# A change to a kernel

A Trainium2 kernel in raw Bass. Each change is traced through the code before it is run; then its result is given, and at the end why.

## The inputs

From the reference program:

~~~python
kernel_name = 'mk_xattn_ffn_d1_seqx_r2_3bbf11'
~~~

The reference program's inputs, by name, type and shape:

~~~text
x: float32 [8, 512, 512]
ctx_1024: float32 [8, 512, 512]
mask_BxS2_bf1: bool [8, 512]
L0_xattn_Wq: float32 [512, 512]
L0_xattn_bq: float32 [512]
L0_xattn_Wk: float32 [512, 512]
L0_xattn_bk: float32 [512]
L0_xattn_Wv: float32 [512, 512]
L0_xattn_bv: float32 [512]
L0_xattn_Wo: float32 [512, 512]
L0_xattn_bo: float32 [512]
L0_ffn_Ws: float32 [512, 8]
L0_ffn_bs: float32 [8]
L0_ffn_W1: float32 [8, 512, 2048]
L0_ffn_b1: float32 [8, 2048]
L0_ffn_W2: float32 [8, 2048, 512]
L0_ffn_b2: float32 [8, 512]
~~~

## The kernel

This version passes the check below. Parts that the changes do not touch are left out, as marked.

~~~python
import itertools
from contextlib import ExitStack
import concourse.bass as bass
from concourse import mybir
F32 = mybir.dt.float32
F32R = mybir.dt.float32r
BF16 = mybir.dt.bfloat16
F16 = mybir.dt.float16
I32 = mybir.dt.int32
U8 = mybir.dt.uint8
ALU = mybir.AluOpType
ACT = mybir.ActivationFunctionType
AX = mybir.AxisListType
P = 128
QUAD = 32
BANK = 512
MASKED = 2.0 ** 100
B, S, D = 8, 512, 512
H, DH = 16, 32
E, F = 8, 2048
N = B * S
# ... lines 22 to 25 left out
NT = N // P
HG = P // DH
GB = H // HG
NG = B * GB
NGEN = 8
# ... lines 31 to 47 left out
    def wait_ge(self, sem, value):
        if self.passed.get(id(sem), 0) < value:
            self.engine.wait_ge(sem, value)
            self.passed[id(sem)] = value
# ... lines 52 to 55 left out
        self.after, self.line = after, line
# ... lines 57 to 61 left out
        self.parts = {}
        self.lines = {}
    def add(self, engine, step, at, after=(), line=None, takes=None, frees=None, cost=None):
        line = (engine, line or step[0])
        part = Part(engine, step, at + LAG.get(line, 0), cost or COST[engine][step[0]], after, line, takes, frees)
# ... lines 67 to 142 left out
        self.steps = []
# ... lines 144 to 358 left out
def attention_agenda():
# ... lines 360 to 365 left out
    slots = [("wo", c) for c in range(DC)]
# ... lines 367 to 402 left out
        i, before = g - 2, (g - 2) % GB
# ... lines 404 to 517 left out
def attention_moe_kernel(nc, x, ctx_T, mask, Wq, bq, Wk, bk, Wv, bv, Wo, bo,
# ... lines 519 to 526 left out
    with ExitStack() as top:
        def sem(name):
            return top.enter_context(nc.semaphore(name))
        def sb(scope, name, shape, dt=F32):
            return scope.enter_context(nc.sbuf_tensor(name, shape, dt))
        ps_gen = [top.enter_context(nc.psum_tensor(f"ps_gen{i}", [P, BANK], F32)) for i in range(NGEN)]
        ident = sb(top, "ident", [P, P])
        probs = sb(top, "probs", [P, NT, E])
# ... lines 535 to 554 left out
        ws_sb = sb(p1, "ws_sb", [P, DC, QUAD])
        by_row = sb(p1, "by_row", [P, P], F32R)
        bs_b = sb(p1, "bs_b", [P, E])
# ... lines 558 to 575 left out
        max_rows = [by_row[n * QUAD:n * QUAD + HG * TB, :] for n in range(2)]
        p1.close()
        FB = 2 * P
        NPIECE = F // FB
        NF = F // P
        TT = K // P
        PIECES = E * NPIECE
# ... lines 583 to 591 stand in the diff
        w2_raw = [sb(p3, f"w2_raw{i}", [P, 2, D]) for i in range(NR)]
        w1s = [[sb(p3, f"w1_{k}{i}", [P, DC, FB], F32R) for k in ("hi", "lo")] for i in range(NR)]
        w2s = [[sb(p3, f"w2_{k}{i}", [P, 2, D], F32R) for k in ("hi", "lo")] for i in range(NR)]
        b1_cols = sb(p3, "b1_cols", [P, P])
        ones_h = sb(p3, "ones_h", [P, P], BF16)
        tri = sb(p3, "tri", [P, P], BF16)
        after = sb(p3, "after", [P, P], BF16)
# ... lines 599 to 608 stand in the diff
        b2_b = [sb(p3, f"b2_b{i}", [P, D]) for i in range(2)]
        gel_tail = [[sb(p3, f"gel_tail_{k}{i}", [P, K], F32R) for k in ("hi", "lo")] for i in range(2)]
        b2_scaled = [sb(p3, f"b2_scaled{i}", [P, D]) for i in range(TT)]
        y_sb = [sb(p3, f"y_sb{i}", [P, D]) for i in range(TT)]
        y_out = [sb(p3, f"y_out{i}", [P, D]) for i in range(TT)]
        rows = [sb(p3, f"rows{i}", [P, D]) for i in range(TT)]
        blk = [sb(p3, f"blk{i}", [P, B_N, P]) for i in range(2)]
        idx = sb(p3, "idx", [P, E, TT], I32)
        idx_part = sb(p3, "idx_part", [P, E, B_N], I32)
        prob_of = sb(p3, "prob_of", [P, 2 * TT, E])
        turned = [sb(p3, f"turned{i}", [P, DC, P]) for i in range(2)]
        thr = sb(p3, "thr", [P, E], I32)
        cand = sb(p3, "cand", [P, 24], I32)
        cnt = sb(p3, "cnt", [P, 24])
        okc = sb(p3, "okc", [P, 24])
        ind = sb(p3, "ind", [P, 576], BF16)
        marks = sb(p3, "marks", [P, E, 2, NT], BF16)
        totals = sb(p3, "totals", [P, 3 * P], BF16)
        ranked = sb(p3, "ranked", [P, 6, 2, NT])
        slot_i = sb(p3, "slot_i", [P, E, NT], I32)
        low_i = sb(p3, "low_i", [P, E, NT], I32)
        high_i = sb(p3, "high_i", [P, E, NT], I32)
        low_h = sb(p3, "low_h", [P, E, NT], F16)
        high_h = sb(p3, "high_h", [P, E, NT], F16)
        hot_a = sb(p3, "hot_a", [P, NT * 2 * A_N], F16)
        hot_b = sb(p3, "hot_b", [P, NT * 2 * B_N], F16)
# ... lines 635 to 638 left out
        ps_den, ps_first = ps_gen[NGEN - 2], ps_gen[NGEN - 1]
# ... lines 640 to 674 left out
        s_tables, s_offsets, s_sel = sem("s_tables"), sem("s_offsets"), sem("s_sel")
        s_asked, s_counted = sem("s_asked"), sem("s_counted")
        s_marked, s_totalled, s_totals, s_ranked = sem("s_marked"), sem("s_totalled"), sem("s_totals"), sem("s_ranked")
        s_hot, s_listed, s_idx = sem("s_hot"), sem("s_listed"), sem("s_idx")
# ... lines 679 to 693 left out
        def full(*key):
            i, _, fill = agenda.bank[key]
            return s_full[i], fill + 1
        def drained(*key):
            i, use, _ = agenda.bank[key]
            return s_drained[i], use + 1
        def free(*key):
            i, use, _ = agenda.bank[key]
# ... lines 702 to 740 left out
        def hnT_of(n):
            return hnT if n < NT - TB else v_sb[:, n - (NT - TB), :].rearrange("p (c t) -> p c t", c=DC)
        def wide_rt(t):
            return t[:, :].rearrange("p (t a) -> p t a", a=1).to_broadcast([P, TB, E])
# ... lines 745 to 747 left out
        def pick(w, part, h):
            return qst[2][:, 2 * "kq".index(w) + part, h * P:(h + 1) * P]
# ... lines 750 to 758 left out
        def kept(w, g, part):
            return qk_rows["qk".index(w), g % 2, part]
        def kept_rows(w, g, part):
            return kept(w, g, part).rearrange("(h d) s -> d h s", d=DH)
        x1_stored = [(s_x1_store[i], 16 * agenda.residuals[i]) for i in range(NX)]
        hn_stored = [(s_hn_store[i], 16 * agenda.residuals[i]) for i in range(NX)] + [(s_probs_store, 16 * B)]
        projections_done = [full("proj", "q", NG - 1), full("proj", "k", NG - 1), full("v", B - 1, TB - 1)]
# ... lines 766 to 776 stand in the diff
            return TT + ex * (TT + NQ)
        def turned_of(ex, r):
            if ex == 0:
# ... lines 780 to 794 left out
        order = [(ex, j) for ex in range(E) for j in range(NF)]
# ... lines 796 to 799 left out
        def three(psum, pairs, e):
            n = len(pairs)
            for i, ((wh, wl), (mh, ml)) in enumerate(pairs):
                e.matmul(psum, lhsT=wh, rhs=mh, start=(i == 0), stop=False)
                e.matmul(psum, lhsT=wh, rhs=ml, start=False, stop=False)
                last = e.matmul(psum, lhsT=wl, rhs=mh, start=False, stop=(i == n - 1))
            return last
        def sync_program(e):
# ... lines 808 to 817 left out
            def load_b2(ex):
# ... lines 819 to 821 left out
                e.dma_start(b2_b[k][:, :], b2[ex:ex + 1, :].to_broadcast([P, D])).then_inc(s_b2[k], 16)
            for kind, *at in agenda.order["sync"]:
                if kind == "first":
                    what, t = at
                    src = (x_tok if what == "x" else ctx_T[0])[t * P:(t + 1) * P, :]
                    e.dma_start(tile_in(what, 0, t), src).then_inc(s_first_in[what][t], 16)
                elif kind == "small":
                    e.dma_start(ws_sb[:, :, 0:E], Ws.rearrange("(c p) n -> p c n", p=P)).then_inc(s_small_in, 16)
                    e.dma_start(bs_b[:, :], bs.rearrange("(a n) -> a n", a=1).to_broadcast([P, E])).then_inc(s_small_in, 16)
                    e.dma_start(bo_b[:, :], bo.rearrange("(a n) -> a n", a=1).to_broadcast([P, D])).then_inc(s_small_in, 16)
# ... lines 832 to 858 left out
                elif kind == "mask_row":
# ... lines 860 to 865 left out
                    src = raw(mask_rows[b:b + 1, :]).rearrange("p (a n) -> p a n", a=1).to_broadcast([1, HG, S])
                    e.dma_start(raw(kst[k][ROW_MASK:ROW_MASK + 1, :, :]), src).then_inc(s_mask_row[k], 16)
# ... lines 868 to 916 left out
                elif kind == "choice_out":
# ... lines 918 to 920 left out
                    e.dma_start(dst, probs[:, b * TB:(b + 1) * TB, :]).then_inc(s_probs_store, 16)
            on.wait_ge(s_asked, 1)
# ... lines 923 to 929 left out
        def gpsimd_program(e):
# ... lines 931 to 936 left out
            def slot_free(key):
# ... lines 938 to 948 left out
                else:
                    on.wait_ge(*full("route", *at))
                    on.wait_ge(s_hn_store[residual_slot(*at)], 16 * agenda.residual_no[tuple(at)])
            e.memset(ident[:, :], 0.0).then_inc(s_ident, 1)
            on.wait_ge(s_ident, 1)
            e.affine_select(out=ident[:, :], in_=ident[:, :], compare_op=ALU.not_equal, fill=1.0, base=0,
                            pattern=[[-1, P]], channel_multiplier=1).then_inc(s_ident, 1)
            e.memset(half[:, :], -0.5).then_inc(s_ident, 1)
            for kind, *at in agenda.order["pool"]:
# ... lines 958 to 980 left out
                elif kind == "small":
                    on.wait_ge(s_ones_rows[0], 2)
                    e.memset(ws_sb[:, :, E:QUAD], 0.0).then_inc(s_ws0, 1)
                elif kind == "load":
# ... lines 985 to 987 left out
                    src = (x_tok if what == "x" else ctx_T.rearrange("b d s -> (b d) s"))[(b * TB + t) * P:(b * TB + t + 1) * P, :]
                    e.dma_start(tile_in(what, b, t), src).then_inc(s_x_in[agenda.slot[key]], 16)
# ... lines 990 to 1007 left out
                elif kind == "recip":
# ... lines 1009 to 1013 left out
                    e.tensor_copy(rden_wide[:, :, :].rearrange("p t (h d) -> p t h d", d=DH),
                                  rden[:, :].rearrange("p (h t d) -> p t h d", t=TB, d=1).to_broadcast([P, TB, HG, DH])
# ... lines 1016 to 1024 left out
                elif kind == "tables":
                    for s, value in projections_done:
                        on.wait_ge(s, value)
                    n = 0
                    def made(instruction):
                        nonlocal n
# ... lines 1031 to 1040 stand in the diff
                    made(e.memset(ones_h[:, :], 1.0))
                    made(e.affine_select(out=tri[:, :], in_=ones_h[:, :], compare_op=ALU.is_ge, fill=0.0,
                                         base=0, pattern=[[1, P]], channel_multiplier=-1))
                    made(e.memset(after[:, :], 0.0))
                    for n4 in range(4):
                        c = slice(n4 * NT, (n4 + 1) * NT)
                        made(e.affine_select(out=after[c, c], in_=ones_h[c, c], compare_op=ALU.is_gt, fill=0.0,
                                             base=0, pattern=[[1, NT]], channel_multiplier=-1))
                    for n2 in range(2):
                        made(e.memset(after[2 * n2 * NT:(2 * n2 + 1) * NT, (2 * n2 + 1) * NT:(2 * n2 + 2) * NT], 1.0))
                    assert n == TABLES
            def gather(ex):
# ... lines 1053 to 1059 left out
                else:
                    if ex >= 3:
                        on.wait_ge(s_tr, TT * (ex - 1))
                    for n in range(B_N):
# ... lines 1064 to 1074 left out
            for ex in range(E):
# ... lines 1076 to 1090 left out
                if ex == E - 2:
                    for tt in range(TT):
                        on.wait_ge(s_idx, idx_done(E - 1))
                        on.wait_ge(s_y, TT * (E - 1))
                        for other in range(TT):
                            on.wait_ge(s_add[other], 16 * (E - 1))
                        e.indirect_dma_start(y_sb[tt][:, :], None, out_tok,
                                             bass.IndirectOffsetOnAxis(ap=idx[:, E - 1, tt:tt + 1], axis=0)).then_inc(s_sum_in[tt], 16)
            for tt in range(TT):
                on.wait_ge(s_add[tt], 16 * E)
        def scalar_program(e):
            on = Waiter(e)
            for kind, *at in agenda.order["act"]:
# ... lines 1104 to 1125 left out
                elif kind == "proj" and at[2] == DC - 1:
                    w, g, _ = at
# ... lines 1128 to 1147 left out
                elif kind == "sum":
                    g, h, t = at
                    c = slice(h * TB + t, h * TB + t + 1)
                    psum = ps("max", g, h, t)
# ... lines 1152 to 1201 left out
            def rows_hi(ex, tt):
                r = ex * TT + tt
                on.wait_ge(s_tr, r + 1)
                if ex >= 2:
                    on.wait_ge(s_up, NF * (ex - 1))
                e.activation(hT[ex % 2][0][:, :, tt * P:(tt + 1) * P], turned_of(ex, r), ACT.Copy).then_inc(s_hT_hi, 1)
# ... lines 1208 to 1218 left out
            for tt in range(TT):
                rows_hi(0, tt)
            gelu(0)
            for i, (ex, j) in enumerate(order):
# ... lines 1223 to 1229 left out
                if j == NF - 1 and ex < E - 1:
                    on.wait_ge(*prob_landed(ex))
                    for tt in range(TT):
                        on.wait_ge(s_yb, TT * ex + tt + 1)
# ... lines 1234 to 1241 stand in the diff
                turn, i = agenda.ln_turn[key], stat_slot(key)
                e.bn_stats(stat[i][:, :], src).then_inc(s_ln, 1)
                on.wait_ge(s_ln, 3 * turn + 1)
# ... lines 1245 to 1251 left out
            for kind, *at in agenda.order["dve"]:
# ... lines 1253 to 1259 left out
                elif kind == "turn_lo":
                    b, t = at
                    hi, lo = xT
                    cols = slice(t * P, (t + 1) * P)
# ... lines 1264 to 1271 left out
                elif kind == "tables":
                    on.wait_ge(s_tables, TABLES)
# ... lines 1274 to 1292 left out
                elif kind == "bias":
# ... lines 1294 to 1298 left out
                    e.tensor_tensor(bias_q[:, :, :], bias_cols[:, 0:DC].rearrange("p (b c) -> p b c", b=1).to_broadcast([P, B, DC]),
                                    keep[:, :].rearrange("p (b c) -> p b c", c=1).to_broadcast([P, B, DC]), ALU.mult).then_inc(s_any, 1)
# ... lines 1301 to 1397 left out
                elif kind == "x1_norm":
# ... lines 1399 to 1403 left out
                    else:
                        if t < TB - 2:
                            on.wait_ge(s_av, NPAIR * NG)
                        else:
                            on.wait_ge(*full("back", b - 1, TB - 1))
                            on.wait_ge(s_x1, NT)
                        on.wait_ge(s_x1_kept, t + 1)
                        normalise(("x1", b, t), ps("out", b, t)[:, :], drained_sem("out", b, t), hn_tile(b, t))
                elif kind == "back":
# ... lines 1413 to 1415 left out
                    parts = ps("back", b, t)[:, 0:P].rearrange("p (c w) -> p w c", w=QUAD)[:, 0:E, :]
                    e.reduce_sum(probs[:, n, :], parts, AX.X).then_inc(drained_sem("back", b, t), 1)
                    on.wait_ge(*drained("back", b, t))
                    e.tensor_tensor(probs[:, n, :], probs[:, n, :], bs_b[:, :], ALU.add).then_inc(s_lg, 1)
# ... lines 1420 to 1426 left out
                elif kind == "choice":
                    b, = at
                    v = probs[:, b * TB:(b + 1) * TB, :]
# ... lines 1430 to 1435 left out
            n_sel = 0
            def mark():
                nonlocal n_sel
                n_sel += 1
                return s_sel, 1
            def start_search():
                e.memset(thr[:, :], 0).then_inc(*mark())
            def ask(group, k):
                ne, nc_ = len(group), 1 << BITS[group]
                if k == 0:
                    e.memset(cnt[:, :], float(K)).then_inc(*mark())
                cand_v = cand[:, 0:ne * nc_].rearrange("p (e j) -> p e j", j=nc_)
                ind_v = ind[:, 0:NT * ne * (nc_ - 1)].rearrange("p (t e j) -> p t e j", e=ne, j=nc_ - 1)
                on.wait_ge(s_offsets, 2)
                on.wait_ge(s_sel, n_sel)
                e.tensor_tensor(cand_v, offsets[group][:, k:k + 1, :].to_broadcast([P, ne, nc_]),
# ... lines 1452 to 1461 stand in the diff
                    e.tensor_tensor(ind[:, 0:NT // 2 * n], ind[:, 0:NT // 2 * n], ind[:, NT // 2 * n:NT * n], ALU.add).then_inc(*mark())
                    on.wait_ge(s_sel, n_sel)
                    e.tensor_tensor(ind[:, 0:NT // 4 * n], ind[:, 0:NT // 4 * n], ind[:, NT // 4 * n:NT // 2 * n], ALU.add).then_inc(s_asked, 1)
            def answer(group, k):
                ne, nc_ = len(group), 1 << BITS[group]
# ... lines 1467 to 1473 stand in the diff
                e.scalar_tensor_tensor(okc_v, cnt_v, float(K), cand_v.bitcast(F32), ALU.is_ge, ALU.mult).then_inc(*mark())
                on.wait_ge(s_sel, n_sel)
                e.reduce_max(thr[:, group[0]:group[0] + ne].bitcast(F32), okc_v, AX.X).then_inc(*mark())
            def mark_chosen(group):
                ne, e0 = len(group), group[0]
                wide_thr = thr[:, e0:e0 + ne].bitcast(F32).rearrange("p (e a) -> p e a", a=1).to_broadcast([P, ne, NT])
                mine = probs[:, :, e0:e0 + ne].rearrange("p t e -> p e t")
                on.wait_ge(s_sel, n_sel)
# ... lines 1482 to 1495 stand in the diff
                on.wait_ge(s_sel, n_sel)
                e.tensor_single_scalar(low_i[:, c, :], slot_i[:, c, :], A_N - 1, ALU.bitwise_and).then_inc(*mark())
                t_low = n_sel
                e.tensor_single_scalar(high_i[:, c, :], slot_i[:, c, :], 5, ALU.arith_shift_right).then_inc(*mark())
                t_high = n_sel
                on.wait_ge(s_sel, t_low)
                e.tensor_copy(low_h[:, c, :], low_i[:, c, :]).then_inc(*mark())
                on.wait_ge(s_sel, t_high)
                e.tensor_copy(high_h[:, c, :], high_i[:, c, :]).then_inc(*mark())
            def hot_view(tile, ne, width):
                return tile[:, 0:NT * ne * width].rearrange("p (t e a) -> p t e a", e=ne, a=width)
            def hot_low(exps):
                ne, e0 = len(exps), exps[0]
                on.wait_ge(s_listed, listed_before(exps))
                on.wait_ge(s_sel, n_sel)
                e.tensor_tensor(hot_view(hot_a, ne, A_N),
                                low_h[:, e0:e0 + ne, :].rearrange("p e (t a) -> p t e a", a=1).to_broadcast([P, NT, ne, A_N]),
                                dig_a[:, :].rearrange("p (t e a) -> p t e a", t=1, e=1).to_broadcast([P, NT, ne, A_N]),
                                ALU.is_equal).then_inc(*mark())
# ... lines 1515 to 1520 stand in the diff
                                ALU.is_equal).then_inc(*mark())
                on.wait_ge(s_sel, n_sel)
                e.tensor_tensor(hot_view(hot_b, ne, B_N), hot_view(hot_b, ne, B_N),
                                tok[:, :].rearrange("p (t e a) -> p t e a", e=1, a=1).to_broadcast([P, NT, ne, B_N]),
                                ALU.mult).then_inc(s_hot, 1)
            def write_idx(exps):
# ... lines 1527 to 1536 stand in the diff
                if round_at(i - 1) is not None:
                    answer(REST, round_at(i - 1))
                if round_at(i) is not None:
                    ask(REST, round_at(i))
                if i == MARK_AT:
                    mark_chosen(REST)
                if i == MARK_AT + 1:
                    keep_totals(REST)
                if i == MARK_AT + 2:
# ... lines 1546 to 1559 stand in the diff
                answer(FIRST, k)
            mark_chosen(FIRST)
            keep_totals(FIRST)
            slots(FIRST)
# ... lines 1564 to 1569 stand in the diff
                on.wait_ge(s_blk[ex % 2], 16 * B_N * ((ex + 1) // 2))
                on.wait_ge(s_hT_lo, r - 1)
                e.transpose(turned[r % 2][:, :, :].rearrange("p c (a i) -> p a c i", i=QUAD),
                            blk[ex % 2][:, n * tt:n * (tt + 1), :].rearrange("p a (c d) -> p a c d", d=QUAD)).then_inc(s_tr, 1)
            def rows_lo(ex, tt):
                r = ex * TT + tt
                cols = slice(tt * P, (tt + 1) * P)
                on.wait_ge(s_hT_hi, r + 1)
                if ex >= 2:
                    on.wait_ge(s_up, NF * (ex - 1))
                hi, lo = hT[ex % 2]
                e.tensor_tensor(lo[:, :, cols], turned_of(ex, r), raw(hi[:, :, cols]), ALU.subtract).then_inc(s_hT_lo, 1)
# ... lines 1582 to 1602 left out
                e.tensor_tensor(w1s[n][1][:, :, :], w1_raw[n][:, :, :], raw(w1s[n][0][:, :, :]), ALU.subtract).then_inc(s_split_early, 1)
            def early_w2_lo(n):
                on.wait_ge(s_split_act, 2 * n + 2)
                e.tensor_tensor(w2s[n][1][:, :, :], w2_raw[n][:, :, :], raw(w2s[n][0][:, :, :]), ALU.subtract).then_inc(s_split_early, 1)
# ... lines 1607 to 1621 stand in the diff
                        on.wait_ge(*prob_landed(ex))
                        on.wait_ge(s_sum_b2, tt + 1)
                        on.wait_ge(s_add[tt], 16 * ex)
                        e.scalar_tensor_tensor(y_out[tt][:, :], ps_y[tt], prob(ex, tt), b2_scaled[tt][:, :],
                                               ALU.mult, ALU.add).then_inc(s_yb, 1)
                elif j == NF - 1:
                    on.wait_ge(s_b2[ex % 2], 16 * (ex // 2 + 1))
                    for tt in range(TT):
                        if tt < TT - 1:
                            on.wait_ge(s_y_full, (TT - 1) * ex + tt + 1)
                        else:
                            on.wait_ge(s_down, NF * (ex + 1))
# ... lines 1634 to 1637 left out
                if BODY - TT <= i < BODY:
                    tt = i - (BODY - TT)
                    on.wait_ge(s_b2_scaled, tt + 1)
                    on.wait_ge(s_sum_in[tt], 16)
# ... lines 1642 to 1651 stand in the diff
            for kind, *at in agenda.order["pe"]:
                if kind == "turn":
                    b, t = at
                    psum, tile = ps("turn", b, t), tile_in("x", b, t)
                    on.wait_ge(*free("turn", b, t))
                    on.wait_ge(s_norm_x, b * TB + t + 1)
                    for c in range(DC):
                        last = e.transpose(psum[:, c * P:(c + 1) * P], tile[:, c * P:(c + 1) * P], ident[:, :])
                    last.then_inc(full_sem("turn", b, t), 1)
# ... lines 1661 to 1668 left out
                elif kind == "v":
                    b, t = at
                    cols = slice(t * P, (t + 1) * P)
# ... lines 1672 to 1677 left out
                elif kind == "proj":
# ... lines 1679 to 1681 left out
                    psum = ps("proj", w, g)[:, :]
                    src = xT if w == "q" else cT
# ... lines 1684 to 1696 left out
                    last = e.matmul(psum, lhsT=wl, rhs=src[0][:, i, :], start=False, stop=(i == DC - 1))
                    if i == DC - 1:
                        last.then_inc(full_sem("proj", w, g), 1)
# ... lines 1700 to 1727 left out
                elif kind == "rden":
# ... lines 1729 to 1731 left out
                    for t in range(TB):
                        last = e.transpose(ps("rden", g)[:, t * P:(t + 1) * P], rden_wide[:, t, :], ident[:, :])
                    last.then_inc(full_sem("rden", g), 1)
# ... lines 1735 to 1741 left out
                elif kind == "att":
# ... lines 1743 to 1749 left out
                    for kt, h in itertools.product(tiles, range(HG)):
                        last = e.matmul(ps("att", g)[h * DH:(h + 1) * DH, :], lhsT=v_sb[:, kt, (c4 * HG + h) * DH:(c4 * HG + h + 1) * DH],
                                        rhs=p_ring[((g * KT + kt) * HG + h) % NP_][:, :], start=(kt == 0), stop=(kt == KT - 1))
                    last.then_inc(s_av, 1)
                elif kind in ("outa", "osum", "out"):
# ... lines 1755 to 1763 left out
                    for c in range(first, stop):
# ... lines 1765 to 1767 left out
                        last = e.matmul(ps(*key)[:, :], lhsT=ol, rhs=w_hi["o"][:, c, :], start=False, stop=(c in (GB // 2 - 1, GB - 1)))
# ... lines 1769 to 1771 left out
                    else:
                        last.then_inc(full_sem(*key), 1)
                elif kind == "route":
# ... lines 1775 to 1778 left out
                    for c in range(DC):
                        last = e.transpose(ps("route", b, t)[:, c * P:(c + 1) * P], tile[:, c * P:(c + 1) * P], ident[:, :])
                    last.then_inc(full_sem("route", b, t), 1)
                elif kind == "logits":
# ... lines 1783 to 1788 left out
                    for c in range(DC):
                        last = e.matmul(ps("logits", b, t)[c * QUAD:(c + 1) * QUAD, 0:P], lhsT=ws_sb[:, c, :], rhs=own[:, c, :],
                                        start=True, stop=True)
                    last.then_inc(full_sem("logits", b, t), 1)
# ... lines 1793 to 1797 left out
            def count(group, k):
                ne, nc_ = len(group), 1 << BITS[group]
                part = NT // 4 * ne * (nc_ - 1)
# ... lines 1801 to 1830 stand in the diff
                a = hot_a[:, 0:NT * ne * A_N].rearrange("p (t m) -> p t m", t=NT)
                b = hot_b[:, 0:NT * ne * B_N].rearrange("p (t m) -> p t m", t=NT)
                on.wait_ge(s_hot, listed_before(exps) + 1)
# ... lines 1834 to 1840 stand in the diff
                    count(REST, round_at(i - 1))
                if i == MARK_AT + 1:
# ... lines 1843 to 1852 stand in the diff
                    keep_busy(4)
            total(FIRST)
# ... lines 1855 to 1861 stand in the diff
                    on.wait_ge(s_hT_lo, tt - 1)
                on.wait_ge(s_rows[tt], 16)
                for c in range(DC):
                    last = e.transpose(ps_tr[tt % 2][:, c * P:(c + 1) * P], rows[tt][:, c * P:(c + 1) * P], ident[:, :])
                last.then_inc(s_tr, 1)
            def up(m):
                ex, j = divmod(m, NF)
                n = m // 2
                w = w1s[n % NR]
                col = slice((j % 2) * P, (j % 2 + 1) * P)
# ... lines 1872 to 1878 left out
            def down_tile(m, tt):
                ex, j = divmod(m, NF)
# ... lines 1881 to 1883 left out
                c = slice(tt * P, (tt + 1) * P)
# ... lines 1885 to 1890 left out
                return e.matmul(ps_y[tt], lhsT=gl, rhs=wh, start=False, stop=(j == NF - 1))
            def down(m):
                ex, j = divmod(m, NF)
                for tt in range(TT):
                    last = down_tile(m, tt)
                    if j == NF - 1 and tt < TT - 1:
                        last.then_inc(s_y_full, 1)
                last.then_inc(s_down, 1)
            def up_half(m, n2, high):
                w = w1s[0]
                col = slice(m * P, (m + 1) * P)
                toks = slice(n2 * (K // 2), (n2 + 1) * (K // 2))
                psum = ps_up[m][:, toks]
                if high:
                    on.wait_ge(s_hT_hi, 2 * n2 + 2)
                    on.wait_ge(s_split_act, 1)
                    for c in range(DC):
                        e.matmul(psum, lhsT=w[0][:, c, col], rhs=hT[0][0][:, c, toks], start=(c == 0), stop=False)
                    return
                on.wait_ge(s_hT_lo, 2 * n2 + 2)
                for c in range(DC):
                    e.matmul(psum, lhsT=w[0][:, c, col], rhs=hT[0][1][:, c, toks], start=False, stop=False)
                on.wait_ge(*w1_split(0))
                for c in range(DC):
                    last = e.matmul(psum, lhsT=w[1][:, c, col], rhs=hT[0][0][:, c, toks], start=False, stop=(c == DC - 1))
                if n2 == 1:
# ... lines 1917 to 1922 stand in the diff
            turn_rows(3)
            up_half(1, 0, True)
            up_half(0, 0, False)
            up_half(1, 0, False)
# ... lines 1927 to 1945 stand in the diff
                sync_program(e)
            @block.gpsimd
            def _(e):
                gpsimd_program(e)
            @block.scalar
            def _(e):
                scalar_program(e)
            @block.vector
            def _(e):
                vector_program(e)
            @block.tensor
            def _(e):
# ... lines 1958 to 1961 left out
def kernel(**inputs):
# ... lines 1963 to 1967 left out
    for name in _INS:
# ... lines 1969 to 1978 left out
        args.append(nc.dram_tensor(f"in_{name}", a.shape, mybir.dt.from_np(a.dtype), kind="ExternalInput").ap())
# ... lines 1980 to 1984 left out
    mask_rows = nc.dram_tensor("mask_rows", inputs['mask_BxS2_bf1'].shape, F32R, kind="Internal").ap()
# ... lines 1986 to 1989 left out
~~~

## The check

Each version is built for the chip and then run in the instruction-level simulator with its race detector on. The run must end, and the outputs must be finite and agree with the reference within bounds. A version can fail by a data race, a semaphore race, a deadlock, NaN or inf, wrong values, a read of memory that it has not written, or a refusal by the build. The simulator fills memory that was never written with NaN and refuses most reads of bytes that still belong to an earlier tile. The race detector takes semaphore waits and drains, with what follows from them, as order. Queue order serves between TensorE's matmuls and transposes, except in the row-tile case below; on another engine it does not order a compute instruction's write after an earlier compute instruction's read, whatever the distance. It also counts as data races, when nothing orders them, two engines on one PSUM bank and 32-partition quadrant, reads included; two matmuls from different row tiles of one tiling mode into one bank and quadrant; and two Pool instructions in which different Q7 cores both read or both write the same 16 partitions, the cores being counted from each operand's start partition. A wait on an engine's compute instruction covers its earlier compute instructions. Most reads of SBUF or PSUM bytes last written under another tensor's name are refused, padding included.

## Change 1, to the kernel above

~~~diff
--- before.py
+++ after.py
@@ -583,9 +583,12 @@
         NR = 3
         A_N, B_N = QUAD, K // QUAD
         TOK0 = N // 2
-        FIRST, REST = (0, 1), tuple(range(2, E))
-        BITS = {FIRST: 3, REST: 2}
-        SHIFTS = {g: list(range(30 - BITS[g], -1, -BITS[g])) for g in (FIRST, REST)}
+        FIRST, SECOND, REST = (0,), (1,), tuple(range(2, E))
+        BITS = {FIRST: 4, SECOND: 4, REST: 2}
+        SHIFTS = {g: list(range(30 - BITS[g], -1, -BITS[g])) for g in (FIRST, SECOND, REST)}
+        for g in (FIRST, SECOND):
+            SHIFTS[g].append(0)
+        MARKS = 2 * NT
         p3 = ExitStack()
         sb(p3, "pad3", [P, 32])
         w1_raw = [sb(p3, f"w1_raw{i}", [P, DC, FB]) for i in range(NR)]
@@ -599,10 +602,12 @@
         tok = sb(p3, "tok", [P, NT], F16)
         dig_a = sb(p3, "dig_a", [P, A_N], F16)
         dig_b = sb(p3, "dig_b", [P, B_N], F16)
-        count_of = sb(p3, "count_of", [P, 8], I32)
+        count_of = sb(p3, "count_of", [P, 16], I32)
         shift_of = {g: sb(p3, f"shift_of{len(g)}", [P, len(SHIFTS[g])], I32) for g in (FIRST, REST)}
+        shift_of[SECOND] = shift_of[FIRST]
         sb(p3, "pad4", [P, 96])
         offsets = {g: sb(p3, f"offsets{len(g)}", [P, len(SHIFTS[g]), 1 << BITS[g]], I32) for g in (FIRST, REST)}
+        offsets[SECOND] = offsets[FIRST]
         hT = [[sb(p3, f"hT_{k}{i}", [P, DC, K], F32R) for k in ("hi", "lo")] for i in range(2)]
         gel = [sb(p3, f"gel{i}", [P, K]) for i in range(2)]
         gel_s = [[sb(p3, f"gel_{k}{i}", [P, K], F32R) for k in ("hi", "lo")] for i in range(2)]
@@ -766,11 +771,23 @@
         def round_at(i):
             return i - 2 if 2 <= i < 2 + len(SHIFTS[REST]) else None
         MARK_AT = 2 + len(SHIFTS[REST])
-        HOT_AT = {0: (1,), MARK_AT + 3: (2, 3), MARK_AT + 7: (4, 5), MARK_AT + 11: (6, 7)}
+        HOT_AT = {MARK_AT + 3: (2, 3), MARK_AT + 7: (4, 5), MARK_AT + 11: (6, 7)}
         def rounds_before(group):
-            return 0 if group == FIRST else len(SHIFTS[FIRST])
-        def pairs_of(group):
-            return [(e0, e0 + 1) for e0 in group[::2]]
+            return sum(len(SHIFTS[g]) for g in (FIRST, SECOND, REST)[:(FIRST, SECOND, REST).index(group)])
+        def asked_before(group):
+            return {FIRST: 0, SECOND: 2 * rounds_before(SECOND), REST: 2 * rounds_before(REST)}[group]
+        def nth(group):
+            return (FIRST, SECOND, REST).index(group) + 1
+        def units_of(group):
+            return [group] if len(group) == 1 else [(e0, e0 + 1) for e0 in group[::2]]
+        def columns(group, n):
+            w = MARKS * len(units_of(group)[0])
+            return slice(n * w, (n + 1) * w)
+        def search_bank(group):
+            return ps_first if group == SECOND else ps_den
+        def count_bank(group, k):
+            return ps_gen[5] if group == SECOND and k < BEFORE else search_bank(group)
+        BEFORE = 3
         def listed_before(exps):
             return {0: 0, 1: 1, 2: 2, 4: 3, 6: 4}[exps[0]]
         def idx_done(ex):
@@ -1031,10 +1048,11 @@
                         n += 1
                         instruction.then_inc(s_tables, 1)
                         on.wait_ge(s_tables, n)
-                    made(e.iota(count_of[:, :], pattern=[[1, 8]], base=0, channel_multiplier=0))
-                    for group in (FIRST, REST):
-                        made(e.iota(shift_of[group][:, :], pattern=[[-BITS[group], len(SHIFTS[group])]], base=SHIFTS[group][0],
-                                    channel_multiplier=0))
+                    made(e.iota(count_of[:, :], pattern=[[1, 16]], base=0, channel_multiplier=0))
+                    made(e.iota(shift_of[REST][:, :], pattern=[[-BITS[REST], len(SHIFTS[REST])]], base=SHIFTS[REST][0], channel_multiplier=0))
+                    steps = len(SHIFTS[FIRST]) - 1
+                    made(e.iota(shift_of[FIRST][:, 0:steps], pattern=[[-BITS[FIRST], steps]], base=SHIFTS[FIRST][0], channel_multiplier=0))
+                    made(e.memset(shift_of[FIRST][:, steps:steps + 1], SHIFTS[FIRST][steps]))
                     made(e.iota(tok[:, :], pattern=[[P, NT]], base=-TOK0, channel_multiplier=1, allow_small_or_imprecise_dtypes=True))
                     made(e.iota(dig_a[:, :], pattern=[[1, A_N]], base=0, channel_multiplier=0, allow_small_or_imprecise_dtypes=True))
                     made(e.iota(dig_b[:, :], pattern=[[1, B_N]], base=0, channel_multiplier=0, allow_small_or_imprecise_dtypes=True))
@@ -1234,8 +1252,8 @@
                         if ex > 0:
                             on.wait_ge(s_add[tt], 16 * ex)
                         e.activation(y_out[tt][:, :], y_sb[tt][:, :], ACT.Copy, scale=prob(ex, tt)).then_inc(s_y, 1)
-                if ex + 1 < E and NF - 6 <= j < NF - 2:
-                    rows_hi(ex + 1, j - (NF - 6))
+                if ex + 1 < E and NF - 5 <= j < NF - 1:
+                    rows_hi(ex + 1, j - (NF - 5))
         def vector_program(e):
             on = Waiter(e)
             def statistics(key, src):
@@ -1452,10 +1470,13 @@
                                 thr[:, group[0]:group[0] + ne].rearrange("p (e a) -> p e a", a=1).to_broadcast([P, ne, nc_]),
                                 ALU.bitwise_or).then_inc(*mark())
                 on.wait_ge(s_sel, n_sel)
-                e.tensor_tensor(ind_v, probs[:, :, group[0]:group[0] + ne].rearrange("p t (e a) -> p t e a", a=1)
-                                .to_broadcast([P, NT, ne, nc_ - 1]),
-                                cand_v.bitcast(F32)[:, :, 1:nc_].rearrange("p (a e) j -> p a e j", a=1)
-                                .to_broadcast([P, NT, ne, nc_ - 1]), ALU.is_ge).then_inc(*(mark() if group == REST else (s_asked, 1)))
+                halves = 1 if group == REST else 2
+                for n in range(halves):
+                    ts = slice(n * NT // halves, (n + 1) * NT // halves)
+                    size = [P, NT // halves, ne, nc_ - 1]
+                    e.tensor_tensor(ind_v[:, ts, :, :], probs[:, ts, group[0]:group[0] + ne].rearrange("p t (e a) -> p t e a", a=1).to_broadcast(size),
+                                    cand_v.bitcast(F32)[:, :, 1:nc_].rearrange("p (a e) j -> p a e j", a=1).to_broadcast(size), ALU.is_ge
+                                    ).then_inc(*(mark() if group == REST else (s_asked, 1)))
                 if group == REST:
                     n = ne * (nc_ - 1)
                     on.wait_ge(s_sel, n_sel)
@@ -1467,7 +1488,7 @@
                 cand_v = cand[:, 0:ne * nc_].rearrange("p (e j) -> p e j", j=nc_)
                 cnt_v = cnt[:, 0:ne * nc_].rearrange("p (e j) -> p e j", j=nc_)
                 okc_v = okc[:, 0:ne * nc_].rearrange("p (e j) -> p e j", j=nc_)
-                part = ps_den[:, 0:NT // 4 * ne * (nc_ - 1)].rearrange("p (t e j) -> p e j t", e=ne, j=nc_ - 1)
+                part = count_bank(group, k)[:, 0:NT // 4 * ne * (nc_ - 1)].rearrange("p (t e j) -> p e j t", e=ne, j=nc_ - 1)
                 on.wait_ge(s_counted, rounds_before(group) + k + 1)
                 e.reduce_sum(cnt_v[:, :, 1:nc_], part, AX.X).then_inc(*mark())
                 on.wait_ge(s_sel, n_sel)
@@ -1482,14 +1503,15 @@
                 e.tensor_tensor(marks[:, e0:e0 + ne, 0, :], mine, wide_thr, ALU.is_gt).then_inc(*mark())
                 e.tensor_tensor(marks[:, e0:e0 + ne, 1, :], mine, wide_thr, ALU.is_equal).then_inc(s_marked, 1)
             def keep_totals(group):
-                n = len(pairs_of(group)) * P
-                on.wait_ge(s_totalled, 1 if group == FIRST else 2)
-                e.tensor_copy(totals[:, 0:n], ps_first[:, 0:n] if group == FIRST else ps_den[:, 0:n]).then_inc(s_totals, 1)
+                n = len(units_of(group)) * P
+                rows_ = MARKS * len(units_of(group)[0])
+                on.wait_ge(s_totalled, nth(group))
+                e.tensor_copy(totals[0:rows_, 0:n], (ps_den if group == REST else ps_first)[0:rows_, 0:n]).then_inc(s_totals, 1)
             def slots(group):
                 ne, e0 = len(group), group[0]
                 c = slice(e0, e0 + ne)
-                rank = ps_den[:, 0:ne * 2 * NT].rearrange("p (e m t) -> p e m t", m=2, t=NT)
-                on.wait_ge(s_ranked, 1 if group == FIRST else 2)
+                rank = search_bank(group)[:, 0:ne * 2 * NT].rearrange("p (e m t) -> p e m t", m=2, t=NT)
+                on.wait_ge(s_ranked, nth(group))
                 e.tensor_tensor(ranked[:, 0:ne, :, :], rank, marks[:, c, :, :], ALU.mult).then_inc(*mark())
                 on.wait_ge(s_sel, n_sel)
                 e.scalar_tensor_tensor(slot_i[:, c, :], ranked[:, 0:ne, 0, :], -1.0, ranked[:, 0:ne, 1, :], ALU.add, ALU.add).then_inc(*mark())
@@ -1515,6 +1537,7 @@
             def hot_high(exps):
                 ne, e0 = len(exps), exps[0]
                 on.wait_ge(s_listed, listed_before(exps))
+                on.wait_ge(s_sel, n_sel)
                 e.tensor_tensor(hot_view(hot_b, ne, B_N),
                                 high_h[:, e0:e0 + ne, :].rearrange("p e (t a) -> p t e a", a=1).to_broadcast([P, NT, ne, B_N]),
                                 dig_b[:, :].rearrange("p (t e a) -> p t e a", t=1, e=1).to_broadcast([P, NT, ne, B_N]),
@@ -1527,10 +1550,10 @@
                 on.wait_ge(s_listed, listed_before(exps) + 1)
                 for n, ex in enumerate(exps):
                     for r in range(P // QUAD):
-                        src = ps_den[n * A_N:(n + 1) * A_N, n * B_N + r:(n + 1) * B_N:P // QUAD]
+                        src = search_bank(exps)[n * A_N:(n + 1) * A_N, n * B_N + r:(n + 1) * B_N:P // QUAD]
                         e.tensor_scalar(idx[r * QUAD:(r + 1) * QUAD, ex, :], src, float(TOK0), None, ALU.add).then_inc(s_idx, 1)
                     for q in range(NQ if ex > 0 else 0):
-                        src = ps_den[n * A_N:(n + 1) * A_N, n * B_N:(n + 1) * B_N]
+                        src = search_bank(exps)[n * A_N:(n + 1) * A_N, n * B_N:(n + 1) * B_N]
                         e.tensor_scalar(idx_part[q * QUAD:(q + 1) * QUAD, ex, :], src, float(NQ), float(NQ * TOK0 + q), ALU.mult, ALU.add
                                         ).then_inc(s_idx, 1)
             def route_beside(i):
@@ -1546,14 +1569,30 @@
                     slots(REST)
                 if i in HOT_AT:
                     hot_low(HOT_AT[i])
-                    if i == 0:
-                        hot_high(HOT_AT[i])
-                if i > 0 and i - 1 in HOT_AT and i > 1:
+                if i - 1 in HOT_AT:
                     hot_high(HOT_AT[i - 1])
+                if i - 2 in HOT_AT:
+                    write_idx(HOT_AT[i - 2])
+            def second_before(i):
+                if i in (1, 2):
+                    answer(SECOND, BEFORE + 2 * i)
                 if i == 1:
-                    write_idx(HOT_AT[0])
-                if i > 2 and i - 2 in HOT_AT:
-                    write_idx(HOT_AT[i - 2])
+                    ask(SECOND, BEFORE + 3)
+                if i == 2:
+                    mark_chosen(SECOND)
+                if i == 3:
+                    slots(SECOND)
+                    hot_high((1,))
+                if i == 4:
+                    write_idx((1,))
+            def second_behind(i):
+                if i in (0, 1):
+                    answer(SECOND, BEFORE + 2 * i + 1)
+                    ask(SECOND, BEFORE + 2 * i + 2)
+                if i == 2:
+                    keep_totals(SECOND)
+                if i == 3:
+                    hot_low((1,))
             start_search()
             for k in range(len(SHIFTS[FIRST])):
                 ask(FIRST, k)
@@ -1564,6 +1603,10 @@
             hot_low((0,))
             hot_high((0,))
             write_idx((0,))
+            ask(SECOND, 0)
+            for k in range(2):
+                answer(SECOND, k)
+                ask(SECOND, k + 1)
             def turn_blocks(ex, tt):
                 r = ex * TT + tt
                 n = P // QUAD
@@ -1607,15 +1650,21 @@
             rows_lo(0, 0)
             rows_lo(0, 1)
             early_w1_lo(0)
+            answer(SECOND, 2)
+            ask(SECOND, 3)
             rows_lo(0, 2)
             rows_lo(0, 3)
             early_w2_lo(0)
+            answer(SECOND, 3)
+            ask(SECOND, 4)
             early_w1_lo(1)
             early_w2_lo(1)
             gelu_lo(0)
             for i, (ex, j) in enumerate(order):
+                second_before(i)
                 if i + 1 < len(order):
                     gelu_lo(i + 1)
+                second_behind(i)
                 if i == len(order) - 1:
                     for tt in range(TT):
                         on.wait_ge(s_tail, tt + 1)
@@ -1642,10 +1691,10 @@
                     e.tensor_tensor(b2_scaled[tt][:, :], b2_scaled[tt][:, :], y_sb[tt][:, :], ALU.add).then_inc(s_sum_b2, 1)
                 if j % 2 == 1 and i // 2 + EARLY < PIECES:
                     split_piece(i // 2 + EARLY)
-                if ex + 1 < E and NF - 7 <= j < NF - 3:
-                    turn_blocks(ex + 1, j - (NF - 7))
                 if ex + 1 < E and NF - 6 <= j < NF - 2:
-                    rows_lo(ex + 1, j - (NF - 6))
+                    turn_blocks(ex + 1, j - (NF - 6))
+                if ex + 1 < E and NF - 5 <= j < NF - 1:
+                    rows_lo(ex + 1, j - (NF - 5))
         def tensor_program(e):
             on = Waiter(e)
             on.wait_ge(s_ident, 2)
@@ -1801,30 +1850,32 @@
                 for i in range(NGEN):
                     on.wait_ge(s_drained[i], agenda.bank_uses[i])
                 on.wait_ge(s_tables, TABLES)
-                on.wait_ge(s_asked, rounds_before(group) + k + 1)
                 parts = 1 if group == REST else 4
                 for n in range(parts):
-                    last = e.matmul(ps_den[:, 0:part], lhsT=ones_h[:, :], rhs=ind[:, n * part:(n + 1) * part], start=(n == 0), stop=(n == parts - 1))
+                    on.wait_ge(s_asked, asked_before(group) + (k + 1 if group == REST else 2 * k + 1 + n // 2))
+                    last = e.matmul(count_bank(group, k)[:, 0:part], lhsT=ones_h[:, :], rhs=ind[:, n * part:(n + 1) * part], start=(n == 0), stop=(n == parts - 1))
                 last.then_inc(s_counted, 1)
             def keep_busy(n, psum=ps_gen[2]):
                 on.wait_ge(s_drained[2], agenda.bank_uses[2])
                 on.wait_ge(s_split_act, 1)
                 for _ in range(n):
                     e.matmul(psum[:, :], lhsT=w1s[0][0][:, 0, 0:P], rhs=w1s[0][0][:, 0:2, :], start=True, stop=True)
-            def pair_marks(e0):
-                return marks[:, e0:e0 + 2, :, :].rearrange("p e m t -> p (e m t)")
+            def marks_of(unit):
+                return marks[:, unit[0]:unit[0] + len(unit), :, :].rearrange("p e m t -> p (e m t)")
             def total(group):
-                psum = ps_first if group == FIRST else ps_den
-                on.wait_ge(s_marked, 1 if group == FIRST else 2)
-                for n, (e0, _) in enumerate(pairs_of(group)):
-                    last = e.matmul(psum[:, n * P:(n + 1) * P], lhsT=pair_marks(e0), rhs=ones_h[:, :], start=True, stop=True)
+                psum = ps_den if group == REST else ps_first
+                on.wait_ge(s_marked, nth(group))
+                for n, unit in enumerate(units_of(group)):
+                    last = e.matmul(psum[0:MARKS * len(unit), n * P:(n + 1) * P], lhsT=marks_of(unit), rhs=ones_h[:, :], start=True, stop=True)
                 last.then_inc(s_totalled, 1)
             def rank_all(group):
-                on.wait_ge(s_totals, 1 if group == FIRST else 2)
-                for n, (e0, _) in enumerate(pairs_of(group)):
-                    c = slice(n * P, (n + 1) * P)
-                    e.matmul(ps_den[:, c], lhsT=tri[:, :], rhs=pair_marks(e0), start=True, stop=False)
-                    last = e.matmul(ps_den[:, c], lhsT=totals[:, c], rhs=after[:, :], start=False, stop=True)
+                on.wait_ge(s_totals, nth(group))
+                psum = search_bank(group)
+                for n, unit in enumerate(units_of(group)):
+                    w = MARKS * len(unit)
+                    c = columns(group, n)
+                    e.matmul(psum[:, c], lhsT=tri[:, :], rhs=marks_of(unit), start=True, stop=False)
+                    last = e.matmul(psum[:, c], lhsT=totals[0:w, n * P:(n + 1) * P], rhs=after[0:w, 0:w], start=False, stop=True)
                 last.then_inc(s_ranked, 1)
             def list_slots(exps):
                 ne = len(exps)
@@ -1834,7 +1885,7 @@
                 if exps == (1,):
                     on.wait_ge(s_hT_lo, TT)
                 for t in range(NT):
-                    last = e.matmul(ps_den[0:ne * A_N, 0:ne * B_N], lhsT=a[:, t, :], rhs=b[:, t, :], start=(t == 0), stop=(t == NT - 1))
+                    last = e.matmul(search_bank(exps)[0:ne * A_N, 0:ne * B_N], lhsT=a[:, t, :], rhs=b[:, t, :], start=(t == 0), stop=(t == NT - 1))
                 last.then_inc(s_listed, 1)
             def route_beside(i):
                 if round_at(i - 1) is not None:
@@ -1843,10 +1894,20 @@
                     total(REST)
                 if i == MARK_AT + 2:
                     rank_all(REST)
-                if i == 1:
-                    list_slots(HOT_AT[0])
-                if i > 2 and i - 2 in HOT_AT:
+                if i - 2 in HOT_AT:
                     list_slots(HOT_AT[i - 2])
+            def second_before(i):
+                if i in (0, 1):
+                    count(SECOND, BEFORE + 2 * i + 1)
+                if i == 2:
+                    total(SECOND)
+            def second_behind(i):
+                if i in (0, 1):
+                    count(SECOND, BEFORE + 2 * i + 2)
+                if i == 2:
+                    rank_all(SECOND)
+                if i == 3:
+                    list_slots((1,))
             for k in range(len(SHIFTS[FIRST])):
                 count(FIRST, k)
                 if k > 1:
@@ -1855,7 +1916,11 @@
             rank_all(FIRST)
             keep_busy(12)
             list_slots((0,))
-            keep_busy(12)
+            keep_busy(2)
+            count(SECOND, 0)
+            keep_busy(4)
+            count(SECOND, 1)
+            keep_busy(4)
             def turn_rows(tt):
                 on.wait_ge(s_idx, idx_done(0))
                 if tt >= 2:
@@ -1917,6 +1982,8 @@
                     last.then_inc(s_up, 1)
             for tt in range(3):
                 turn_rows(tt)
+                if tt == 2:
+                    count(SECOND, 2)
                 if tt < 2:
                     keep_busy(2, ps_up[1])
             up_half(0, 0, True)
@@ -1927,19 +1994,22 @@
             for m in range(2):
                 up_half(m, 1, True)
                 up_half(m, 1, False)
+            count(SECOND, 3)
             up(2)
             for i, (ex, j) in enumerate(order[:BODY]):
                 if i > 1:
                     up(i + 1)
                 route_beside(i)
+                second_before(i)
                 down(i)
+                second_behind(i)
             for m in range(BODY + 1, len(order)):
                 up(m)
             for tt in range(TT):
                 for m in range(BODY, len(order)):
                     last = down_tile(m, tt)
                 last.then_inc(s_tail, 1)
-        TABLES = 15
+        TABLES = 16
         with nc.Block() as block:
             @block.sync
             def _(e):
~~~

### Trace

1. Hunks in order.
- Constants: groups FIRST (0,), SECOND (1,) and REST; BITS 4, 4, 2; a final shift of 0 appended; MARKS = 64.
- SBUF: `count_of` goes to 16 columns; `shift_of` and `offsets` are resized and shared by SECOND.
- Helpers: HOT_AT loses key 0; `rounds_before`, `asked_before`, `nth`, `units_of`, `columns`, `search_bank` (bank 7 for SECOND) and `count_bank` (bank 5 for SECOND with k < 3).
- Pool tables: an iota split plus a memset.
- Scalar and vector: `rows_hi`, `turn_blocks` and `rows_lo` each move one j later.
- `ask`: two halves, two `s_asked` increments. `answer`, `keep_totals`, `slots`, `write_idx`: bank and shape.
- `hot_high`: an added `s_sel` wait. New `second_before` and `second_behind` on vector and tensor.
- Tensor: `count`, `total`, `rank_all`, `list_slots` and the preamble. TABLES becomes 16.

2. Shifts. FIRST is range(26, -1, -4) = 26, 22, 18, 14, 10, 6, 2, then 0, so 8 rounds. The last round reuses bits 2 and 3. Do overlapping bits spoil the search? A candidate is `thr | j`. Column 0 is thr itself with count K, and `reduce_max` takes the largest candidate whose count reaches K. A candidate that raises bits 2 or 3 was already rejected at round 6, and adding low bits only lowers its count. The result stays the largest qualifying value.

3. Sizes. `ind` needs 32 * 1 * 15 = 480 of 576 columns. `cand`, `cnt` and `okc` use 16 of 24. Halves are columns 0..239 and 240..479, and `part` = 120, so quarters 0 and 1 lie in half 0 and quarters 2 and 3 in half 1. `2 * k + 1 + n // 2` matches.

4. Tables count. count_of 1, REST shift 1, FIRST shift 1, memset 1, tok 1, dig_a and dig_b 2, ones_h, tri and after 3, four selects, two memsets: 16. This equals TABLES. The memset fills column 7 of `shift_of[FIRST]`, and the iota fills 0..6. The lines that build `offsets` from these are left out.

5. Semaphore bases. FIRST ends with `s_asked` = 16. SECOND starts at 16 and ends at 32. REST starts at 32, so its first count waits for 33. `s_counted` bases are 0, 8 and 16. `s_marked`, `s_totalled`, `s_totals` and `s_ranked` run 1, 2, 3. All agree.

6. Space. `count_of` grows 32 bytes, the FIRST shifts fall from 40 to 32, and the FIRST offsets rise from 320 to 512. Growth is about 216 bytes. The total and the overlay on the closed scope cannot be formed from printed lines.

7. Bank 5 for counts 0..2. The assignment of `ps_y`, `ps_up` and `ps_tr` is left out. If bank 5 belongs to `ps_y`, is vector's read in `answer(SECOND, 2)` ordered before `down(0)`? Tensor runs `count(SECOND, 3)` before `down(0)`. It waits on `s_asked` from `ask(SECOND, 3)`, issued after that answer, and a wait on this compute instruction covers the engine's earlier compute instructions. That use is ordered.

8. Bank 7 from round 3 on. If it holds turned rows, `up_half(m, 1, False)` has waited `s_hT_lo` for 4 before `count(SECOND, 3)`, so both row readers have finished (`rows_lo` itself waits on `s_hT_hi`). REST stays in bank 6.

9. Vector and tensor order of the SECOND rounds.
- Before the loop, vector asks 0..4 and answers 0..3. Tensor counts 0..3.
- i = 0: tensor counts 4, runs `down(0)`, counts 5. Vector does `gelu_lo(1)`, answers 4, asks 5.
- i = 1: vector answers 5, asks 6, `gelu_lo(2)`, answers 6, asks 7. Tensor counts 6, `down(1)`, counts 7.
- i = 2: vector answers 7, marks, `gelu_lo(3)`, keeps totals. Tensor totals, `down(2)`, ranks.

Each `up(i + 1)` comes before the gelu that needs it, so no cycle appears. REST's `ask(REST, 0)` belongs to i = 2. The call position of vector's `route_beside` is left out, but the printed loop head puts `second_before(2)`, which frees `ind`, at the very start of the iteration.

10. Totals at half height. `total` writes partitions 0..63 and `keep_totals` copies `totals[0:64, 0:128]`. `rank_all` reads `totals[0:64, 0:128]` against `after[0:64, 0:64]`. Its output is columns 0..63 on 128 partitions, and `slots` reads exactly 2 * 32 = 64 columns. Nothing unwritten is touched.

11. Hot tiles at i = 3. Vector issues, in order:
- `slots(SECOND)` and `hot_high((1,))` from `second_before`;
- `gelu_lo(4)`;
- `hot_low((1,))` from `second_behind`.

Which of these posts `s_hot`? `hot_low` ends `ALU.is_equal).then_inc(*mark())`, which is `s_sel`. `hot_high` ends `ALU.mult).then_inc(s_hot, 1)`. For FIRST and for REST the low tile comes first, so the increment at the end of `hot_high` covers both tiles. For (1,) the order is reversed, and `s_hot` reaches 2 before `hot_low` is issued.

12. Consumer. `list_slots((1,))` waits `s_hot` for `listed_before(exps) + 1` = 2 and `s_hT_lo` for TT, then reads `lhsT=a[:, t, :]`, which is `hot_a`. No wait on `s_sel` is printed there. Could another wait on tensor cover `hot_low`? `down(3)` needs the gelu parts of j = 3, whose low part was made at vector i = 2. `up(4)` was issued earlier, and `gelu_lo(4)` itself depends on it. The `count(REST, 0)` ask precedes i = 3. Some wait lines of `up` and `down_tile` are left out, but their operands at m = 3 and 4 predate `hot_low`.

The write of `hot_a[:, 0:1024]` by vector and its read by tensor are therefore unordered. The read may also find expert 0's one-hot digits, giving wrong token indices. Those columns were written by expert 0 under the same name, so no unwritten read arises.

13. Does vector's own wait help? `hot_low` waits `s_listed` for 1, which protects only the first listing. `write_idx((1,))` waits for listing 2, after the damage. Nothing closes the pair.

14. Rows moved by one j. NF = 16, so `turn_blocks` runs at j = 10..13, and `rows_hi` and `rows_lo` at 11..14. `turn_blocks(tt + 1)` at the same j as `rows_lo(tt)` needs `s_hT_lo` = r - 1, given by the previous j. `rows_hi(tt)` needs the transpose issued one j before. All are done before the next expert's up at j = 15. No fault.

15. Weighing. The `hot_a` pair lacks order on any schedule, and a race is reported before any comparison of outputs. Stale digits would otherwise give wrong values. Hidden layout and bank choices are lesser risks. Forecast: a data race on `hot_a` between vector's `hot_low((1,))` and tensor's `list_slots((1,))`.

Verdict before the run: it fails with a data race (chance of passing: 4 in 100).

### Result

The version failed with a data race.

~~~text
RaceCondition: Single-core race (core 0)
WRITE(hot_a) without proper synchronization with prior op READ(hot_a) which is PE instruction #3972, but this WRITE is only synchronized with PE instructions through #3958.
Prior Instruction I-16363 :  PE Matmult wait:S[s_hot]>=2 out=[dt.float32@ps_gen7_set:[[512, 32], [1, 16]]] in=[dt.float16@hot_b_set:[[1024, 128], [1, 16]], dt.float16@hot_a_set:[[2048, 128], [1, 32]]] start_tensor_calc=True stop_tensor_calc=False tile_size=(128, 32) tile_position=(0, 0) 
Current Instruction I-9185 : DVE TensorTensor out=[dt.float16@hot_a_set:[[2048, 128], [1, 1024]]] in=[dt.float16@low_h_set+32:[[256, 128], [1, 32], [0, 32]], dt.float16@dig_a_set:[[32, 128], [0, 32], [1, 32]]] op=AluOpType.is_equal  update:S[s_sel]++1
~~~

## Trying a fix

Steps 11 and 12 found it: the WRITE I-9185 is `hot_low((1,))` on `hot_a`, and PE #3972, I-16363, is the `list_slots((1,))` read after `s_hot` >= 2. The write is ordered only behind PE #3958. Low tile must precede `hot_high`'s increment.

~~~diff
--- before.py
+++ after.py
@@ -1583,5 +1583,5 @@
                 if i == 3:
                     slots(SECOND)
-                    hot_high((1,))
+                    hot_low((1,))
                 if i == 4:
                     write_idx((1,))
@@ -1593,5 +1593,5 @@
                     keep_totals(SECOND)
                 if i == 3:
-                    hot_low((1,))
+                    hot_high((1,))
             start_search()
             for k in range(len(SHIFTS[FIRST])):
~~~

With `hot_low((1,))` first, `hot_high`'s `s_sel` waits and final `s_hot` increment cover both tiles, as for the other groups. Counts and space are unchanged. `gelu_lo(4)` between them needs `up(4)`, issued before `list_slots((1,))`, so no cycle shows. The remaining risk is a fault that the first one hid: bank 7 reuse, or the rows moved by one j against left-out waits. The printed lines show none. Chance of passing: 82 in 100.

The patched version passed the check.

The pass confirms that ordering the two calls removes the race and that no other fault stops the check; the patched version was not run on a chip. This cures the fault: `hot_low((1,))` is issued first, and `hot_high`'s waits cover it before `s_hot` rises. It adds no wait and gives up no part of the change; only the calls' places round `gelu_lo(4)` are exchanged. By the printed lines, issuing both calls, low first, in either function should also serve; neither was run.

## Why change 1 failed

The check's rule decides it: another engine's access needs a semaphore, and a wait on an engine's compute instruction covers that instruction, that engine's earlier compute instructions and what they had waited for, but no later one. The passing kernel called `hot_low` before `hot_high` at i = 0, which protected the pair.

A chip could be harmed too (not run): the Trainium skill's page "Trainium Architecture — The Big Picture" says engines run in parallel and synchronize only through semaphores. The listing could use expert 0's digits or partly written ones.

The trace in hindsight. Steps 11 and 12 hold and decided it. The report of a write after a read fits step 12's stale digits. Recounted: 8 rounds, 16 table instructions, `s_asked` bases 0, 16 and 32, 216 bytes of growth. Steps 7 and 8 rest on conditional bank uses in left-out lines, and steps 4, 6, 9 and 12 each note left-out lines. The pass of the patched version settles these doubts for the simulator: it differs from the failing one only in the two exchanged calls.

To carry over. When a change splits or reorders compute calls that fill several buffers behind one semaphore, find which call raises it and check that every other fill is either issued earlier on that engine, so that the increment covers it, or ordered before the read by some other wait.
